# A change to a kernel

A Trainium2 kernel in raw Bass. Each change is traced through the code before it is run; then its result is given, and at the end why.

## The inputs

From the reference program:

~~~python
kernel_name = 'mk_conv_seq_d4_conv_nchw192_r2_d48526'
~~~

The reference program's inputs, by name, type and shape:

~~~text
x: float32 [4, 96, 64, 64]
L0_conv_norm_w: float32 [96]
L0_conv_norm_b: float32 [96]
L0_conv_w_in: float32 [192, 96]
L0_conv_ssm_in_w: float32 [192, 96]
L0_conv_x_proj_w: float32 [4, 24, 96]
L0_conv_dt_w: float32 [4, 96, 8]
L0_conv_dt_b: float32 [4, 96]
L0_conv_A_logs: float32 [384, 8]
L0_conv_Ds: float32 [384]
L0_conv_out_norm_w: float32 [96]
L0_conv_out_norm_b: float32 [96]
L0_conv_ssm_out_w: float32 [96, 96]
L0_conv_w_out: float32 [96, 96]
L1_conv_norm1_g: float32 [96]
L1_conv_norm1_b: float32 [96]
L1_conv_w_sed: float32 [16, 96, 96]
L1_conv_proj_w: float32 [96, 96]
L1_conv_proj_b: float32 [96]
L1_conv_norm2_g: float32 [96]
L1_conv_norm2_b: float32 [96]
L1_conv_fc1_w: float32 [96, 384]
L1_conv_fc1_b: float32 [384]
L1_conv_fc2_w: float32 [384, 96]
L1_conv_fc2_b: float32 [96]
L2_conv_bn_gamma: float32 [96]
L2_conv_bn_beta: float32 [96]
L2_conv_qkv_w: float32 [288, 96]
L2_conv_qkv_b: float32 [288]
L2_conv_dm_w: float32 [49, 32, 7, 7]
L2_conv_dm_b: float32 [49]
L2_conv_rel_bias: float32 [49, 6]
L2_conv_proj_w: float32 [96, 96]
L2_conv_proj_b: float32 [96]
L2_conv_c1_w: float32 [384, 96]
L2_conv_c1_b: float32 [384]
L2_conv_c2_w: float32 [96, 384]
L2_conv_c2_b: float32 [96]
L3_conv_x_proj_weight: float32 [4, 38, 96]
L3_conv_dt_projs_weight: float32 [4, 96, 6]
L3_conv_dt_projs_bias: float32 [4, 96]
L3_conv_A_logs: float32 [384, 16]
L3_conv_Ds: float32 [384]
L3_conv_ln_g: float32 [1, 96, 1, 1]
L3_conv_ln_b: float32 [1, 96, 1, 1]
~~~

## The kernel

This version passes the check below. Parts that the changes do not touch are left out, as marked.

~~~python
from contextlib import ExitStack
import numpy as np
import concourse.bass as bass
from concourse import mybir
ALU = mybir.AluOpType
ACT = mybir.ActivationFunctionType
AX_X = mybir.AxisListType.X
F32 = mybir.dt.float32
F32R = mybir.dt.float32r
HL = ("high", "low")
LN_EXP = "natural_log_exp_and_others"
B, C, H, W = 4, 96, 64, 64
HW = H * W
T = B * HW
N = 512
TILES = T // N
EPS = 1e-5
VAR_SCALE = 2.0 ** -12
# ... lines 19 to 25 stand in the diff
        sem = lambda name: ctx.enter_context(nc.semaphore(name))
        center = sb("l0_center", [C, C])
        mean_w = sb("l0_mean_w", [C, C])
        w_in1 = sb("l0_w_in1", [C, C])
        ssm_in = sb("l0_ssm_in", [C, 2 * C])
# ... lines 31 to 68 stand in the diff
            "centered", "squared", "var", "lnvar", "rstd", "normed", "xn"))
# ... lines 70 to 93 stand in the diff
                sp_.dma_start(dst, src).then_inc(s_w, 16)
            for b in range(B):
                sp_.dma_start(X[:, b * HW:(b + 1) * HW], x[b]).then_inc(s_x[b], 16)
        @block.tensor
        def _(pe):
            pe.wait_ge(s_w, 16 * len(weights))
            pe.matmul(banks[0:C, 0, 0:2 * C], w_in1[:], ssm_in[:], start=True, stop=True).then_inc(s_setup, 1)
# ... lines 101 to 107 stand in the diff
                    pe.wait_ge(s_y, n - SLOTS + 1)
                    mm = pe.matmul(p_c[:, 0, :], center[:], a[:, n % SLOTS, :], start=True, stop=True)
                if n < TILES:
                    pe.wait_ge(s_x[n // (TILES // B)], 16)
# ... lines 112 to 144 stand in the diff
                pe.wait_ge(s_silu, m + 1)
                if m:
                    pe.wait_ge(s_lo, m)
                    pe.wait_ge(s_bcp, m)
                pe.matmul(p_bcd, w_bcd[:], a[:, m % SLOTS, :], start=True, stop=True).then_inc(s_bcd, 1)
# ... lines 150 to 187 stand in the diff
            all_steps(step, project)
        @block.scalar
        def _(act):
# ... lines 191 to 205 stand in the diff
                for j in range(GROUP):
                    m = GROUP * g + j
                    p_z, p_g, p_u = p_in[j % 2]
                    act.wait_ge(s_in, 3 * m + 1)
                    if m >= SLOTS:
# ... lines 211 to 263 stand in the diff
            dve.memset(bc_split[:].bitcast(F32), 0.0)
            dve.memset(eps[:, 1:2], 0.5 * float(np.log(VAR_SCALE)))
            dve.memset(eps[:, 0:1], EPS * VAR_SCALE).then_inc(s_const, 1)
            dve.wait_ge(s_setup, 1)
            dve.tensor_copy(w_u[:], banks[0:C, 0, 0:2 * C]).then_inc(s_setup_cp, 1)
# ... lines 269 to 275 stand in the diff
            def normalise(n):
                part = parts_of(n)
                dve.wait_ge(s_rstd, n + 1)
                if n:
                    dve.wait_ge(s_xn, min(n, TILES))
# ... lines 281 to 295 stand in the diff
            def rank_low(m):
                dve.wait_ge(s_hi, m + 1)
                dve.tensor_tensor(split[2 * KR:3 * KR, m % 2, :], p_bcd[0:KR], split[0:KR, m % 2, :],
                                  ALU.subtract).then_inc(s_lo, 1)
            def bc_product(m):
                dve.wait_ge(s_bs, m + 1)
                if m:
                    dve.wait_ge(s_blo, m)
                dve.tensor_tensor(bcp[:], p_bcd[96:128], bs[96:128], ALU.mult).then_inc(s_bcp, 1)
# ... lines 305 to 401 stand in the diff
    xp = w["L0_conv_x_proj_w"]
    per_direction = lambda a: np.reshape(a, (K, C)).T
    rank = xp[:, :R].reshape(K * R, C).T
    b_rows, c_rows = (xp[:, R + j * S:R + (j + 1) * S].reshape(K * S, C).T for j in range(2))
    dt_rank = np.zeros((K, R, K, C), np.float32)
    pick = np.zeros((3, K, S, K, C), np.float32)
    for k in range(K):
        dt_rank[k, :, k] = w["L0_conv_dt_w"][k].T
        pick[0:2, k, :, k] = 1
    return {
        "center": np.eye(C, dtype=np.float32) - np.float32(1 / C),
        "mean_w": np.full((C, C), 1 / C, np.float32),
        "w_in1": w["L0_conv_w_in"][:C],
# ... lines 415 to 427 stand in the diff
        if len(a) == 1:
            return a
        h = len(a) // 2
        return np.concatenate([conj(a[:h]), -a[h:]])
    def mult(a, b):
        if len(a) == 1:
            return a * b
        h = len(a) // 2
        a1, a2, b1, b2 = a[:h], a[h:], b[:h], b[h:]
        return np.concatenate([mult(a1, b1) - mult(conj(b2), a2), mult(b2, a1) + mult(a2, conj(b1))])
    eye = np.eye(16, dtype=np.float32)
    return [[int(mult(eye[i], eye[i ^ k])[k]) for k in range(16)] for i in range(16)]
def sedenion_block(nc, w, X):
    P = 16
    HALVES = T // P // N
    HT = TILES // HALVES
# ... lines 444 to 447 left out
    with ExitStack() as ctx:
        sb = lambda name, shape, dt=F32: ctx.enter_context(nc.sbuf_tensor(name, shape, dt))
        sem = lambda name: ctx.enter_context(nc.semaphore(name))
# ... lines 451 to 458 left out
        cols = sb("l1_cols", [C, 6])
        fc1_b = sb("l1_fc1_b", [128, FB])
        eps = sb("l1_eps", [C, 2])
        s_w, s_const = sem("l1_weights"), sem("l1_constants")
        a_sems = [sem("l1a_" + n) for n in ("xc", "xsq", "var", "lnvar", "rstd", "xhat", "normed", "xn_high", "xn_low",
                                            "weights_high")]
        b_sems = [sem("l1b_" + n) for n in ("y", "gelu_y", "projected", "x1_written", "xc", "xsq", "var", "lnvar",
                                            "rstd", "xhat", "h_in", "fc1", "gelu_h", "fc2", "x_written",
                                            "h_in_high", "h_in_low", "h_high", "h_low")]
        for half in range(HALVES):
            with ExitStack() as part:
                sb = lambda name, shape, dt=F32: part.enter_context(nc.sbuf_tensor(name, shape, dt))
                ps = lambda name, shape: part.enter_context(nc.psum_tensor(name, shape, F32))
                if half == 0:
# ... lines 473 to 475 left out
                    weights = [(center[:], w["center"]), (mean_w[:], w["mean_w"]), (cols[:], w["cols"]),
# ... lines 477 to 508 left out
                    def step(t, q, ahead):
                        if ahead >= 3:
                            center_tile(t + 3, (q + 3) % DEPTH)
                        if ahead >= 1:
                            var_tile(t + 1, (q + 1) % DEPTH)
# ... lines 514 to 520 left out
                def _(act):
# ... lines 522 to 524 left out
                    def step(t, q, ahead):
                        if ahead >= 2:
                            square_tile(t + 2, (q + 2) % DEPTH)
                        act.wait_ge(s_var, t + 1)
                        act.activation(rstd[:, q, :], p_var[q][:], ACT.Ln, bias=eps[:, 0:1], scale=VAR_SCALE).then_inc(s_lnv, 1)
                        act.wait_ge(s_lnv, t + 1)
                        act.activation(rstd[:, q, :], rstd[:, q, :], ACT.Exp, bias=eps[:, 1:2], scale=-0.5).then_inc(s_rstd, 1)
                    act.preload_act_table_set(LN_EXP)
                    act.wait_ge(s_const, 1)
# ... lines 534 to 542 left out
                def _(dve):
                    def step(t, q, ahead):
                        dve.wait_ge(s_rstd, t + 1)
                        dve.tensor_tensor(xhat[:, q % 2, :], p_xc[q][:], rstd[:, q, :], ALU.mult).then_inc(s_xhat, 1)
                        dve.wait_ge(s_xhat, t + 1 + XHAT0)
                        dve.wait_ge(s_lo, rows * (t - 1) + LO0)
                        dve.tensor_scalar(normed[:, q % 2, :], xhat[:, q % 2, :], cols[:, 0:1], cols[:, 1:2],
                                          ALU.mult, ALU.add).then_inc(s_normed, 1)
                        dve.wait_ge(s_normed, t + 1)
                        for v in range(rows):
                            dve.tensor_copy(by_place(xn[0], rows * (t - half * HT) + v), tokens(q, v)).then_inc(s_hi, 1)
                    if half == 0:
                        dve.sem_inc(s_xhat, XHAT0)
                        dve.memset(eps[:, 1:2], 0.5 * float(np.log(VAR_SCALE)))
                        dve.memset(eps[:, 0:1], EPS * VAR_SCALE).then_inc(s_const, 1)
# ... lines 558 to 561 left out
                        dve.tensor_scalar(w_neg[0][:], w_pos[0][:], -1.0, None, ALU.mult).then_inc(s_const, 1)
                    all_tiles(dve, step)
                @block.gpsimd
                def _(pool):
                    def step(t, q, ahead):
                        for v in range(rows):
                            pool.wait_ge(s_hi, rows * t + v + 1)
                            pool.nop(nofuse=True)
                            pool.tensor_tensor(by_place(xn[1], rows * (t - half * HT) + v), tokens(q, v),
                                               by_place(xn[0], rows * (t - half * HT) + v), ALU.subtract).then_inc(s_lo, 1)
                    if half == 0:
# ... lines 573 to 575 left out
                        for low, full, high in ((w_pos[1], w_sed, w_pos[0]), (w_neg[1], w_pos[0], w_sed),
                                                (w_fc1[1], fc1, w_fc1[0]), (w_fc2[1], fc2, w_fc2[0])):
                            pool.tensor_tensor(low[:], full[:], high[:], ALU.subtract)
                    all_tiles(pool, step)
            with ExitStack() as part:
                sb = lambda name, shape, dt=F32: part.enter_context(nc.sbuf_tensor(name, shape, dt))
                ps = lambda name, shape: part.enter_context(nc.psum_tensor(name, shape, F32))
# ... lines 583 to 595 left out
                (s_y, s_gy, s_pr, s_x1, s_xc, s_xsq, s_var, s_lnv, s_rstd, s_xhat, s_hin, s_fc1, s_h, s_fc2, s_out,
# ... lines 597 to 599 left out
                def _(pe):
# ... lines 601 to 604 left out
                    def product(k, i):
                        weight = w_pos if SIGNS[i][k] > 0 else w_neg
                        mm = three_passes(p_y[k % 2][:], [part[:, i ^ k, :] for part in weight],
                                          [part[:, i, :] for part in xn], i == 0, i == P - 1)
                        if i == P - 1:
                            mm.then_inc(s_y, 1)
                    def project(tile):
                        pe.wait_ge(s_gy, tile + 1)
                        pe.wait_ge(s_out, tile - 1 + OUT0)
                        pe.matmul(p_x1[:], w_proj[:], act_y[:], start=True, stop=True).then_inc(s_pr, 1)
                    def centered(tile, par):
                        pe.wait_ge(s_x1, tile + 1)
                        pe.matmul(p_xc[:], center[:], x1[:, par, :], start=True, stop=True).then_inc(s_xc, 1)
                    def variance(tile):
                        pe.wait_ge(s_xsq, tile + 1)
                        pe.matmul(p_var[:], mean_w[:], xsq[:], start=True, stop=True).then_inc(s_var, 1)
# ... lines 621 to 625 left out
                    def mlp_out(tile):
                        for f in range(FB):
                            pe.wait_ge(s_h_lo, FB * tile + f + 1)
                            mm = three_passes(p_out[:], [part[:, f, :] for part in w_fc2],
                                              [part[:, f, :] for part in h_hl], f == 0, f == FB - 1)
                        mm.then_inc(s_fc2, 1)
                    for k in range(P + 2):
                        before, before2 = half * P + k - 1, half * P + k - 2
                        for i in range(P):
                            if k < P:
                                product(k, i)
                            if 0 < k <= P:
                                if i == 1:
                                    project(before)
                                if i == 6:
                                    centered(before, (k - 1) % 2)
# ... lines 642 to 668 left out
                def _(dve):
# ... lines 670 to 681 left out
                    def normalise(tile):
                        dve.wait_ge(s_rstd, tile + 1)
                        dve.tensor_tensor(h_in[:], p_xc[:], rstd[:], ALU.mult).then_inc(s_xhat, 1)
                        dve.wait_ge(s_xhat, tile + 1)
                        dve.tensor_scalar(h_in[:], h_in[:], cols[:, 3:4], cols[:, 4:5],
                                          ALU.mult, ALU.add).then_inc(s_hin, 1)
                        dve.wait_ge(s_hin, tile + 1)
                        dve.tensor_copy(h_in_hl[0][:], h_in[:]).then_inc(s_in_hi, 1)
                    def write_x(k, tile):
                        dve.wait_ge(s_fc2, tile + 1)
                        dve.scalar_tensor_tensor(x_place(k), as_x(p_out[:]), cols[:, 5:6], as_x(x1[:, k % 2, :]),
                                                 ALU.add, ALU.add).then_inc(s_out, 1)
# ... lines 694 to 727 left out
HEADS, HD, WIN = 6, 16, 7
# ... lines 729 to 737 left out
def attention_qkv(nc, w, X, qkv_d, v_d, x_d):
    QK = 2
    with ExitStack() as ctx:
        sb = lambda name, shape, dt=F32: ctx.enter_context(nc.sbuf_tensor(name, shape, dt))
        ps = lambda name, shape: ctx.enter_context(nc.psum_tensor(name, shape, F32))
        sem = lambda name: ctx.enter_context(nc.semaphore(name))
        w_qkv = sb("l2a_w_qkv", [C, 3, C])
        cols = sb("l2a_cols", [C, 8])
        stats = sb("l2a_stats", [C, TILES, 6])
        moments = sb("l2a_moments", [C, 2])
        bias = sb("l2a_bias", [C, 3])
# ... lines 749 to 758 left out
        s_xn, s_mm, s_qk, s_hi, s_lo, s_v = (sem("l2a_" + n) for n in (
# ... lines 760 to 797 left out
        def _(pe):
            def qkv(t, par, first=False):
# ... lines 800 to 803 left out
                for g in range(3):
                    mm = pe.matmul(p_qkv[par][g][:], w_qkv[:, g, :], xn[:, par, :], start=True, stop=True)
# ... lines 806 to 891 left out
def attention_heads(nc, w, qkv_d, v_d, o_d):
    SHIFTS, GROUPS = 4, 2
    CH = 2 * HD
    CP = 8
    HALVES = 2
    HP_PAIRS = PAIRS // HALVES
    CHUNKS = HP_PAIRS // CP
# ... lines 899 to 919 left out
    with ExitStack() as ctx:
        sb = lambda name, shape, dt=F32: ctx.enter_context(nc.sbuf_tensor(name, shape, dt))
        ps = lambda name, shape: ctx.enter_context(nc.psum_tensor(name, shape, F32))
        sem = lambda name: ctx.enter_context(nc.semaphore(name))
# ... lines 924 to 941 left out
        s_w, s_o = sem("l2b_weights"), sem("l2b_o_stored")
        s_img = [sem(f"l2b_img{i}_loaded") for i in range(2)]
        s_v = [sem(f"l2b_v{i}_loaded") for i in range(2)]
        s_bias, s_this, s_conv, s_log, s_turn, s_peak, s_sub, s_exp = (sem("l2b_" + n) for n in (
            "bias", "this_bias", "conv", "logits", "turned", "peak", "shifted", "exp"))
        s_tot, s_rcp, s_vcp, s_pp, s_pv, s_sum, s_osum = (sem("l2b_" + n) for n in (
# ... lines 948 to 1027 left out
        def _(pe):
            def conv(j, n, first=False):
# ... lines 1030 to 1036 left out
                for at, (w_part, x_part, g, dx) in enumerate(passes):
                    row = 2 * CP * ch + SHIFTS * g
                    mm = pe.matmul(p_conv[n % 2][:], w_conv[w_part][:, g, dx, :],
# ... lines 1040 to 1042 left out
            def turn(j, half, g, first=False):
                if not first:
                    pe.wait_ge(s_sub, j * TURNS + max(g - 2, 0))
                for x in range(XT):
                    mm = pe.transpose(p_turn[g % 3][:, x].rearrange("q r t -> q (r t)"),
# ... lines 1048 to 1060 left out
        def _(act):
            def bias(j, head):
# ... lines 1063 to 1172 left out
        def _(pool):
            def scale(j, half):
# ... lines 1175 to 1198 left out
def attention_out(nc, w, X, o_d, x_d):
# ... lines 1200 to 1203 left out
    with ExitStack() as ctx:
        sb = lambda name, shape, dt=F32: ctx.enter_context(nc.sbuf_tensor(name, shape, dt))
        ps = lambda name, shape: ctx.enter_context(nc.psum_tensor(name, shape, F32))
        sem = lambda name: ctx.enter_context(nc.semaphore(name))
# ... lines 1208 to 1213 left out
        cols = sb("l2c_cols", [C, 2])
# ... lines 1215 to 1223 left out
        s_pr, s_x1, s_x1_hi, s_x1_lo, s_c1, s_h, s_h_hi, s_h_lo, s_c2, s_out = (sem("l2c_" + n) for n in (
# ... lines 1225 to 1246 left out
        def _(pe):
# ... lines 1248 to 1251 left out
            def step(t, q, project, mlp_in, mlp_out, load, image):
# ... lines 1253 to 1269 left out
                if mlp_out:
                    pe.wait_ge(s_out, t - 1 + OUT0)
                    for f in range(FB):
                        pe.wait_ge(s_h_lo, FB * t + f + 1 + HLO0)
                        mm = three_passes(p_out[par][:], [part[:, f, :] for part in w_c2],
# ... lines 1275 to 1283 left out
            def step(t, q, project, mlp_in, mlp_out, load, image):
                if mlp_in:
                    for f in range(FB):
                        act.wait_ge(s_c1, FB * (t + 1) + f + 1 + C10)
                        act.wait_ge(s_h_lo, FB * (t - 1) + f + 1 + HLO0)
                        act.activation(h[:, 1 - q % 2, f, :], p_h[f][:], ACT.Gelu, bias=c1_b[:, f:f + 1]).then_inc(s_h, 1)
# ... lines 1290 to 1329 left out
            def step(t, q, project, mlp_in, mlp_out, load, image):
                par = q % 2
                if project:
                    pool.wait_ge(s_x1_hi, t + 3)
                    pool.tensor_tensor(x1_hl[1][:, par, :], x1[:, (q + 2) % KEEP, :], x1_hl[0][:, par, :], ALU.subtract).then_inc(s_x1_lo, 1)
                if mlp_in:
                    for f in range(FB):
                        pool.wait_ge(s_h_hi, FB * (t + 1) + f + 1)
                        pool.tensor_tensor(h_hl[1][:, 1 - par, f, :], h[:, 1 - par, f, :], h_hl[0][:, 1 - par, f, :],
                                           ALU.subtract).then_inc(s_h_lo, 1)
            pool.sem_inc(s_h_lo, HLO0)
            all_tiles(pool, step)
def local_attention_layout(w):
# ... lines 1343 to 1346 left out
    scale = np.where(is_q, np.float32(HD ** -0.5), np.float32(1)).astype(np.float32)
# ... lines 1348 to 1354 left out
    return {
# ... lines 1356 to 1359 left out
        "dm_b": np.tile(g["dm_b"], 2)[:, None],
        "rel_b": np.tile(g["rel_bias"], (2, 1)),
# ... lines 1362 to 1367 left out
def selective_scan(nc, w, X, du_d):
    K, S, R, DL = 4, 16, 6, 8
    G = C // DL
    Q = 48
    PARTS = C // Q
    CHUNKS = HW // N
# ... lines 1374 to 1379 left out
    BUS = 3
    RING = 8
    ON_POOL = (5, 11)
# ... lines 1383 to 1385 left out
    GRP = [(i % YT) * YJ + i // YT for i in range(G)]
    with ExitStack() as ctx:
        sb = lambda name, shape, dt=F32: ctx.enter_context(nc.sbuf_tensor(name, shape, dt))
        ps = lambda name, shape: ctx.enter_context(nc.psum_tensor(name, shape, F32))
        sem = lambda name: ctx.enter_context(nc.semaphore(name))
        xp_dt = sb("l3_xp_dt", [R, K, C])
        dt_w = sb("l3_dt_w", [R, K, C])
        w_dt = sb("l3_w_dt", [C, K, C])
        w_rep = sb("l3_w_rep", [C, K, 2, 128])
        pick = sb("l3_pick", [C, Q // DL, 128], F32R)
# ... lines 1396 to 1401 left out
        cols = sb("l3_cols", [C, 2 * K])
        d_sum = sb("l3_d_sum", [C, 1])
# ... lines 1404 to 1425 left out
        p_bc = ps("l3_p_bc", [128, N])
        s_w, s_setup, s_setup_cp, s_a, s_xt = (sem("l3_" + n) for n in (
            "weights", "setup_mm", "setup_copied", "a", "xt_written"))
        s_dt, s_abs, s_relu, s_exp, s_onee, s_kept, s_log = (sem("l3_" + n) for n in (
            "dt_mm", "dt_abs", "dt_relu", "dt_exp", "one_plus_e", "e_kept", "log_of_one_plus_e"))
# ... lines 1431 to 1437 left out
        s_rep, s_da, s_bu, s_h, s_hc, s_ymm, s_ysum, s_y = (sem("l3_" + n) for n in (
            "delta_replicated", "da", "bu", "h", "hc", "y_triple", "y_whole", "y_taken"))
# ... lines 1440 to 1517 left out
            def step(n, par, more):
                for i in range(RING, G):
                    replicate_du(n, par, i)
                if more:
                    sp_.wait_ge(s_rep, G * n)
                    sp_.nop(nofuse=True)
                    restack(n + 1, 1 - par)
                    store_du(n + 1, 1 - par)
                    for i in range(RING):
                        replicate_du(n + 1, 1 - par, i)
# ... lines 1528 to 1544 left out
            def dt_mm(m, b, k, c, copied):
                pe.wait_ge(s_lo, m + LO0)
                pe.nop(nofuse=True)
                pe.wait_ge(s_ccp, copied + CCP0)
                pe.nop(nofuse=True)
                pe.matmul(p_bc[0:C, :], w_dt[:, k, :], u_of(b, k, c), start=True, stop=True).then_inc(s_dt, 1)
# ... lines 1551 to 1696 left out
            def b_copy(m, par):
                act.wait_ge(s_b, m + 1)
                act.nop(nofuse=True)
                act.wait_ge(s_pbu, len(ON_POOL) * m + PBU0)
                act.nop(nofuse=True)
                act.activation(b_sb[:], p_b[par][:], ACT.Copy).then_inc(s_bcp, 1)
# ... lines 1703 to 1797 left out
            def step(b, n, k, c, par, n1, n2, before):
                if k == 0 and isinstance(c, int) and c == CHUNKS - 1:
                    pool.wait_ge(s_xt, CHUNKS * b + CHUNKS)
                    pool.nop(nofuse=True)
                for i in range(G):
                    if i + BU_AHEAD in ON_POOL:
                        times_b(n, i + BU_AHEAD, par)
                    if n1 and i == 2:
                        delta_u(n + 1, *n1)
                    times_c(n, i, par)
# ... lines 1808 to 1846 left out
            def step(b, n, k, c, par, n1, n2, before):
                for i in range(G):
                    if i < G - 1 and i + 1 not in ON_POOL:
                        times_b(n, i + 1, par)
                    if i == G - 1 and n1:
                        times_b(n + 1, 0, 1 - par)
                    scan(n, k, c, i, par)
# ... lines 1854 to 1856 left out
def channel_norm_out(nc, w, X, out):
    DEPTH = 4
    ST = 2 * N
    with ExitStack() as ctx:
        sb = lambda name, shape, dt=F32: ctx.enter_context(nc.sbuf_tensor(name, shape, dt))
        ps = lambda name, shape: ctx.enter_context(nc.psum_tensor(name, shape, F32))
        sem = lambda name: ctx.enter_context(nc.semaphore(name))
        center = sb("l3n_center", [C, C])
        mean_w = sb("l3n_mean_w", [C, C])
        cols = sb("l3n_cols", [C, 2])
# ... lines 1867 to 1873 left out
        s_w, s_const, s_xc, s_xsq, s_var, s_lnv, s_rstd, s_xhat, s_res = (sem("l3n_" + n) for n in (
            "weights", "constants", "xc", "xsq", "var", "lnvar", "rstd", "xhat", "result"))
# ... lines 1876 to 1906 left out
            def step(t, q, ahead):
                if ahead >= 3:
                    center_tile(t + 3, (q + 3) % DEPTH)
                if ahead >= 1:
                    var_tile(t + 1, (q + 1) % DEPTH)
# ... lines 1912 to 1921 left out
            def step(t, q, ahead):
                if ahead >= 2:
                    square_tile(t + 2, (q + 2) % DEPTH)
                act.wait_ge(s_var, t + 1)
                act.activation(rstd[:, q, :], p_var[q][:], ACT.Ln, bias=eps[:, 0:1], scale=WIDE_VAR_SCALE).then_inc(s_lnv, 1)
                act.wait_ge(s_lnv, t + 1)
                act.activation(rstd[:, q, :], rstd[:, q, :], ACT.Exp, bias=eps[:, 1:2], scale=-0.5).then_inc(s_rstd, 1)
# ... lines 1929 to 1935 left out
            def step(t, q, ahead):
                dve.wait_ge(s_rstd, t + 1)
                dve.tensor_tensor(xhat[:, q % 2, :], p_xc[q][:], rstd[:, q, :], ALU.mult).then_inc(s_xhat, 1)
                dve.wait_ge(s_xhat, t + 1 + XHAT0)
                if q % 2 == 0:
                    dve.wait_ge(s_store[q // 2], 4 * (t - q) + STORE0)
                dve.tensor_scalar(result[:, q // 2, q % 2 * N:(q % 2 + 1) * N], xhat[:, q % 2, :],
                                  cols[:, 0:1], cols[:, 1:2], ALU.mult, ALU.add).then_inc(s_res, 1)
# ... lines 1944 to 1950 left out
def selective_scan_layout(w):
    g = {n[len("L3_conv_"):]: a for n, a in w.items() if n.startswith("L3_conv_")}
    K, S, R, DL, Q = 4, 16, 6, 8, 48
    G = C // DL
    xp = g["x_proj_weight"]
    bc = xp[:, R:].reshape(K, 2, S, 1, C)
    pick = np.zeros((C // Q, Q, Q // DL, S, DL), np.float32)
# ... lines 1958 to 1989 left out
def build(nc, x, w, out):
# ... lines 1991 to 1995 left out
    with ExitStack() as ctx:
        X = ctx.enter_context(nc.sbuf_tensor("x_front", [C, T], F32))
# ... lines 1998 to 2015 left out
        return nc.dram_tensor(name, a.shape, mybir.dt.from_np(a.dtype), kind="ExternalInput").ap()
# ... lines 2017 to 2023 left out
~~~

## The check

Each version is built for the chip and then run in the instruction-level simulator with its race detector on. The run must end, and the outputs must be finite and agree with the reference within bounds. A version can fail by a data race, a semaphore race, a deadlock, NaN or inf, wrong values, a read of memory that it has not written, or a refusal by the build. The simulator fills memory that was never written with NaN and refuses most reads of bytes that still belong to an earlier tile.

## Change 1, to the kernel above

~~~diff
--- before.py
+++ after.py
@@ -19,7 +19,8 @@
 WIDE_VAR_SCALE = 2.0 ** -46
 def gated_ssm_block(nc, x, w, X):
     K, S, R = 4, 8, 8
-    GROUP, SLOTS = 4, 8
+    CHUNKS = K * C // 128
+    GROUP, SLOTS, GATE_SLOTS = 4, 8, 10
     KR, KS = K * R, K * S
     with ExitStack() as ctx:
         sb = lambda name, shape, dt=F32: ctx.enter_context(nc.sbuf_tensor(name, shape, dt))
@@ -31,38 +32,38 @@
         w_u = sb("l0_w_u", [C, 2 * C])
         w_g = sb("l0_w_g", [C, C])
         w_bcd = sb("l0_w_bcd", [C, 128])
-        w_dt = sb("l0_w_dt", [3 * KR, K, C], F32R)
-        pick = sb("l0_pick", [3 * KS, K, C], F32R)
+        w_dt = sb("l0_w_dt", [3 * KR, CHUNKS, 128], F32R)
+        pick = sb("l0_pick", [3 * KS, CHUNKS, 128], F32R)
+        fold = sb("l0_fold", [128, CHUNKS, C])
         w_so = sb("l0_w_so", [C, C])
         w_o = sb("l0_w_o", [C, C])
-        cols = sb("l0_cols", [C, 12])
+        cols = sb("l0_cols", [C, 8])
+        dt_bias = sb("l0_dt_bias", [128, CHUNKS])
         d_sum = sb("l0_d_sum", [C, 1])
         eps = sb("l0_eps", [C, 2])
         a = sb("l0_a", [C, SLOTS, N])
         z = sb("l0_z", [C, SLOTS, N])
-        sg = sb("l0_sg", [C, SLOTS, N])
+        sg = sb("l0_sg", [C, GATE_SLOTS, N])
         sq = sb("l0_sq", [C, 2, N])
         rstd = sb("l0_rstd", [C, 2, N])
         nrm = sb("l0_nrm", [C, 2, N])
-        yz = sb("l0_yz", [C, N])
+        yz = sb("l0_yz", [C, 2, N])
         sgated = sb("l0_sgated", [C, N])
         split = sb("l0_split", [3 * KR, 2, N], F32R)
         bs = sb("l0_bs", [128, N])
         bcp = sb("l0_bcp", [KS, N])
         bc_split = sb("l0_bc_split", [3 * KS, 2, N], F32R)
-        log_part = sb("l0_log_part", [C, K, N])
-        dt = sb("l0_dt", [C, 2, K, N])
-        gain = sb("l0_gain", [C, K, N])
-        half_sum = sb("l0_half_sum", [C, 2, N])
-        whole_sum = sb("l0_whole_sum", [C, 2, N])
-        dt_full = gain[0:3 * KR, 0, 0:K * C].rearrange("p (k c) -> p k c", k=K)
-        pick_full = gain[0:3 * KS, 1, 0:K * C].rearrange("p (k c) -> p k c", k=K)
+        log_part = sb("l0_log_part", [128, CHUNKS, N])
+        dt = sb("l0_dt", [128, 2, CHUNKS, N])
+        gain = sb("l0_gain", [128, CHUNKS, N])
+        dt_full = gain[0:3 * KR, 0, 0:CHUNKS * 128].rearrange("p (k c) -> p k c", k=CHUNKS)
+        pick_full = gain[0:3 * KS, 1, 0:CHUNKS * 128].rearrange("p (k c) -> p k c", k=CHUNKS)
         banks = ctx.enter_context(nc.psum_tensor("l0_p", [128, 8, N], F32))
         p_c, p_v = banks[0:C, 0:2, :], banks[0:C, 2:4, :]
         p_s, p_o = banks[0:C, 2, :], banks[0:C, 3, :]
         p_in = [[banks[0:C, i, :] for i in which] for which in ((0, 1, 2), (3, 4, 5))]
-        p_dt = [banks[0:C, 4 + i, :] for i in range(2)]
-        p_bcd, p_bc = banks[:, 6, :], banks[0:C, 7, :]
+        p_chunk = [banks[:, 4 + i, :] for i in range(CHUNKS)]
+        p_sum, p_bcd = banks[0:C, 4, :], banks[:, 7, :]
         s_w, s_x = sem("l0_weights"), [sem(f"l0_x{b}_loaded") for b in range(B)]
         s_setup, s_setup_cp, s_const = sem("l0_setup_mm"), sem("l0_setup_copied"), sem("l0_constants")
         s_c, s_sq, s_v, s_ln, s_rstd, s_nrm, s_xn = (sem("l0_" + n) for n in (
@@ -70,24 +71,25 @@
         s_in, s_z, s_silu = sem("l0_in_mm"), sem("l0_z_and_gate"), sem("l0_xss")
         s_bcd, s_hi, s_lo, s_bs, s_bcp, s_bhi, s_blo = (sem("l0_" + n) for n in (
             "bcd_mm", "rank_high", "rank_low", "b_copied", "bc_product", "bc_high", "bc_low"))
-        s_dtm, s_abs, s_exp, s_log, s_mx, s_dt, s_bcm, s_gain, s_sum, s_y = (sem("l0_" + n) for n in (
-            "dt_mm", "dt_abs", "dt_exp", "dt_log", "dt_relu", "dt", "bc_mm", "gain", "gain_sums", "y"))
+        s_dtm, s_relu, s_abs, s_exp, s_log, s_dt, s_bcm, s_gain, s_sum, s_y = (sem("l0_" + n) for n in (
+            "dt_mm", "dt_relu", "dt_abs", "dt_exp", "dt_log", "dt", "bc_mm", "gain", "gain_sums", "y"))
         s_ya, s_yz, s_s, s_sgd, s_o, s_out = (sem("l0_" + n) for n in (
             "y_affine", "y_times_z", "s_mm", "s_gated", "o_mm", "x_written"))
         block = ctx.enter_context(nc.Block())
         weights = [(center[:], w["center"]), (mean_w[:], w["mean_w"]), (w_in1[:], w["w_in1"]),
                    (ssm_in[:], w["ssm_in_T"]), (w_g[:], w["w_g_T"]), (w_bcd[:], w["w_bcd_T"]),
-                   (dt_full, w["dt_rank"]), (pick_full, w["pick"]),
-                   (w_so[:], w["ssm_out_T"]), (w_o[:], w["w_out_T"]), (cols[:], w["cols"])]
+                   (dt_full, w["dt_rank"]), (pick_full, w["pick"]), (fold[:], w["fold"]),
+                   (w_so[:], w["ssm_out_T"]), (w_o[:], w["w_out_T"]), (cols[:], w["cols"]),
+                   (dt_bias[:], w["dt_bias"])]
         def tile(m):
             return slice(m * N, (m + 1) * N)
         def parts_of(n):
             return slice(0 if n >= SLOTS else 1, 2 if n < TILES else 1)
         def all_steps(step, silu_group):
-            for t in range(-2, TILES + 2):
+            for t in range(-2, TILES + 3):
                 if t % GROUP == GROUP - 2 and t + 2 < TILES:
                     silu_group((t + 2) // GROUP)
-                step(t, t >= 0 and t < TILES, t + 1 >= 0 and t + 1 < TILES, t + 2 < TILES, t >= 2)
+                step(t, 0 <= t < TILES, 0 <= t + 1 < TILES, t + 2 < TILES, t + 6 < TILES + SLOTS, t >= 3)
         @block.sync
         def _(sp_):
             for dst, src in weights:
@@ -101,7 +103,7 @@
             pe.wait_ge(s_setup_cp, 3)
             def centered(n):
                 if n >= GROUP and n % GROUP == 0 and n <= TILES:
-                    pe.wait_ge(s_silu, n)
+                    pe.wait_ge(s_silu, n - 1)
                 elif n:
                     pe.wait_ge(s_nrm, n)
                 if n >= SLOTS:
@@ -112,33 +114,29 @@
                     mm = pe.matmul(p_c[:, 1, :], center[:], X[:, tile(n)], start=True, stop=True)
                 mm.then_inc(s_c, 1)
             def variance(n):
+                if n >= GROUP and n % GROUP == 0 and n <= TILES:
+                    pe.wait_ge(s_silu, n)
+                if n > SLOTS + 1:
+                    pe.wait_ge(s_sgd, n - SLOTS - 1)
+                    pe.wait_ge(s_out, n - SLOTS - 1)
                 pe.wait_ge(s_sq, n + 1)
-                if n > SLOTS:
-                    pe.wait_ge(s_sgd, n - SLOTS)
-                    pe.wait_ge(s_out, n - SLOTS)
                 for part in range(*parts_of(n).indices(2)):
                     mm = pe.matmul(p_v[:, part, :], mean_w[:], sq[:, part, :], start=True, stop=True)
                 mm.then_inc(s_v, 1)
-            def s_mm(m):
-                pe.wait_ge(s_yz, m + 1)
-                pe.matmul(p_s, w_so[:], yz[:], start=True, stop=True).then_inc(s_s, 1)
-            def o_mm(m):
-                pe.wait_ge(s_sgd, m + 1)
-                pe.matmul(p_o, w_o[:], sgated[:], start=True, stop=True).then_inc(s_o, 1)
             def project(g):
                 for j in range(GROUP):
                     m = GROUP * g + j
-                    pe.wait_ge(s_xn, m + 1)
                     if j == 0:
                         pe.wait_ge(s_nrm, m + GROUP)
                         if g > 1:
-                            pe.wait_ge(s_sgd, m - GROUP)
+                            pe.wait_ge(s_sgd, m - GROUP - 1)
                     elif j == 1 and g:
                         if g > 1:
-                            pe.wait_ge(s_out, GROUP * g - GROUP)
-                        pe.wait_ge(s_mx, K * (GROUP * g - 1))
+                            pe.wait_ge(s_out, GROUP * g - GROUP - 1)
+                        pe.wait_ge(s_y, GROUP * g - 2)
                     elif j >= 2:
                         pe.wait_ge(s_silu, m - 1)
+                    pe.wait_ge(s_xn, m + 1)
                     for out, weight in zip(p_in[j % 2], (w_u[:, C:2 * C], w_g[:], w_u[:, 0:C])):
                         pe.matmul(out, weight, a[:, m % SLOTS, :], start=True, stop=True).then_inc(s_in, 1)
             def bcd(m):
@@ -150,38 +148,54 @@
             def dt_mm(m, k):
                 if k == 0:
                     pe.wait_ge(s_lo, m + 1)
-                if m or k >= 2:
-                    pe.wait_ge(s_mx, K * m + k - 1)
-                pe.matmul(p_dt[k % 2], w_dt[:, k, :], split[:, m % 2, :], start=True, stop=True).then_inc(s_dtm, 1)
+                    if m >= 2:
+                        pe.wait_ge(s_y, m - 1)
+                    if m > 0 and m % GROUP == GROUP - 1 and m + 5 <= TILES:
+                        pe.wait_ge(s_silu, m + 5)
+                pe.matmul(p_chunk[k], w_dt[:, k, :], split[:, m % 2, :], start=True, stop=True).then_inc(s_dtm, 1)
             def bc_mm(m, k):
                 if k == 0:
                     pe.wait_ge(s_blo, m + 1)
-                if m or k:
-                    pe.wait_ge(s_gain, K * m + k)
-                pe.matmul(p_bc, pick[:, k, :], bc_split[:, m % 2, :], start=True, stop=True).then_inc(s_bcm, 1)
-            def step(t, of_t, of_next, of_second, gated):
-                centered(t + 6)
-                if of_t:
-                    bc_mm(t, 0)
+                if m + 1 < TILES:
+                    pe.wait_ge(s_abs, CHUNKS * (m + 1) + k + 1)
+                elif k == 0:
+                    pe.wait_ge(s_y, m)
+                pe.matmul(p_chunk[k], pick[:, k, :], bc_split[:, m % 2, :], start=True, stop=True).then_inc(s_bcm, 1)
+            def sum_mm(m):
+                for k in range(CHUNKS):
+                    pe.wait_ge(s_gain, CHUNKS * m + k + 1)
+                    mm = pe.matmul(p_sum, fold[:, k, :], gain[:, k, :], start=k == 0, stop=k == CHUNKS - 1)
+                mm.then_inc(s_sum, 1)
+            def s_mm(m):
+                pe.wait_ge(s_yz, m + 1)
+                if m < TILES - 1:
+                    pe.wait_ge(s_ln, m + 10)
+                else:
+                    pe.wait_ge(s_sgd, m)
+                    pe.wait_ge(s_out, m)
+                pe.matmul(p_s, w_so[:], yz[:, m % 2, :], start=True, stop=True).then_inc(s_s, 1)
+            def o_mm(m):
+                pe.wait_ge(s_sgd, m + 1)
+                pe.matmul(p_o, w_o[:], sgated[:], start=True, stop=True).then_inc(s_o, 1)
+            def step(t, of_t, of_next, of_second, norms, gated):
+                if norms:
+                    centered(t + 6)
                 if of_next:
-                    dt_mm(t + 1, 0)
-                    dt_mm(t + 1, 1)
-                if of_t:
-                    bc_mm(t, 1)
-                variance(t + 6)
-                if of_next:
-                    dt_mm(t + 1, 2)
-                    dt_mm(t + 1, 3)
-                if of_t:
-                    bc_mm(t, 2)
-                if gated:
-                    s_mm(t - 2)
+                    for k in range(CHUNKS):
+                        dt_mm(t + 1, k)
                 if of_second:
                     bcd(t + 2)
+                if norms:
+                    variance(t + 6)
                 if of_t:
-                    bc_mm(t, 3)
+                    for k in range(CHUNKS):
+                        bc_mm(t, k)
                 if gated:
-                    o_mm(t - 2)
+                    s_mm(t - 3)
+                if of_t:
+                    sum_mm(t)
+                if gated:
+                    o_mm(t - 3)
             for n in range(GROUP):
                 centered(n)
                 variance(n)
@@ -191,15 +205,15 @@
             def square(n):
                 part = parts_of(n)
                 act.wait_ge(s_c, n + 1)
-                if n:
-                    act.wait_ge(s_v, n)
                 act.activation(sq[:, part], p_c[:, part], ACT.Square).then_inc(s_sq, 1)
-            def inverse_std(n):
+            def var_ln(n):
                 part = parts_of(n)
                 act.wait_ge(s_v, n + 1)
                 if n:
                     act.wait_ge(s_nrm, n)
                 act.activation(rstd[:, part], p_v[:, part], ACT.Ln, bias=eps[:, 0:1], scale=VAR_SCALE).then_inc(s_ln, 1)
+            def var_exp(n):
+                part = parts_of(n)
                 act.wait_ge(s_ln, n + 1)
                 act.activation(rstd[:, part], rstd[:, part], ACT.Exp, bias=eps[:, 1:2], scale=-0.5).then_inc(s_rstd, 1)
             def silus(g):
@@ -211,53 +225,56 @@
                         act.wait_ge(s_yz, m - SLOTS + 1)
                     act.activation(z[:, m % SLOTS, :], p_z, ACT.Silu).then_inc(s_z, 1)
                     act.wait_ge(s_in, 3 * m + 2)
-                    if m >= SLOTS:
-                        act.wait_ge(s_sgd, m - SLOTS + 1)
-                    act.activation(sg[:, m % SLOTS, :], p_g, ACT.Silu).then_inc(s_z, 1)
+                    if m >= GATE_SLOTS:
+                        act.wait_ge(s_sgd, m - GATE_SLOTS + 1)
+                    act.activation(sg[:, m % GATE_SLOTS, :], p_g, ACT.Silu).then_inc(s_z, 1)
                     act.wait_ge(s_in, 3 * m + 3)
                     act.activation(a[:, m % SLOTS, :], p_u, ACT.Silu).then_inc(s_silu, 1)
                 act.preload_act_table_set(LN_EXP)
-            def rank_high_and_b(m):
+            def rank_high(m):
                 act.wait_ge(s_bcd, m + 1)
                 if m >= 2:
-                    act.wait_ge(s_dtm, K * (m - 1))
+                    act.wait_ge(s_dtm, CHUNKS * (m - 1))
                 act.activation(split[0:2 * KR, m % 2, :], p_bcd[0:2 * KR], ACT.Copy).then_inc(s_hi, 1)
+            def b_copy(m):
+                act.wait_ge(s_bcd, m + 1)
                 if m:
                     act.wait_ge(s_bcp, m)
                 act.activation(bs[96:128], p_bcd[64:96], ACT.Copy).then_inc(s_bs, 1)
             def dt_abs(m, k):
-                act.wait_ge(s_dtm, K * m + k + 1)
+                act.wait_ge(s_relu, CHUNKS * m + k + 1)
                 if m:
-                    act.wait_ge(s_dt, 2 * (m - 1) + k // 2 + 1)
-                act.activation(log_part[:, k, :], p_dt[k % 2], ACT.Abs, bias=cols[:, 4 + k:5 + k]).then_inc(s_abs, 1)
-            def dt_exp(m, half):
-                act.wait_ge(s_abs, K * m + 2 * half + 2)
-                of = log_part[:, 2 * half:2 * half + 2, :]
-                act.activation(of, of, ACT.Exp, scale=-1.0).then_inc(s_exp, 1)
-            def dt_log(m, half):
-                act.wait_ge(s_exp, 2 * m + half + 1)
-                of = log_part[:, 2 * half:2 * half + 2, :]
-                act.activation(of, of, ACT.Ln, bias=1.0).then_inc(s_log, 1)
-            def step(t, of_t, of_next, of_second, gated):
-                square(t + 6)
+                    act.wait_ge(s_dt, CHUNKS * (m - 1) + k + 1)
+                act.activation(log_part[:, k, :], p_chunk[k], ACT.Abs, bias=dt_bias[:, k:k + 1]).then_inc(s_abs, 1)
+            def dt_exp(m):
+                act.wait_ge(s_abs, CHUNKS * (m + 1))
+                act.activation(log_part[:], log_part[:], ACT.Exp, scale=-1.0).then_inc(s_exp, 1)
+            def dt_log(m):
+                act.wait_ge(s_exp, m + 1)
+                act.activation(log_part[:], log_part[:], ACT.Ln, bias=1.0).then_inc(s_log, 1)
+            def step(t, of_t, of_next, of_second, norms, gated):
+                if norms:
+                    square(t + 6)
                 if of_next:
-                    dt_abs(t + 1, 0)
-                    dt_abs(t + 1, 1)
-                    dt_exp(t + 1, 0)
-                inverse_std(t + 6)
+                    for k in range(CHUNKS):
+                        dt_abs(t + 1, k)
+                if norms:
+                    var_ln(t + 6)
                 if of_next:
-                    dt_abs(t + 1, 2)
-                    dt_abs(t + 1, 3)
-                    dt_log(t + 1, 0)
-                    dt_exp(t + 1, 1)
-                    dt_log(t + 1, 1)
+                    dt_exp(t + 1)
+                if norms:
+                    var_exp(t + 6)
                 if of_second:
-                    rank_high_and_b(t + 2)
+                    rank_high(t + 2)
+                    b_copy(t + 2)
+                if of_next:
+                    dt_log(t + 1)
             act.preload_act_table_set(LN_EXP)
             act.wait_ge(s_const, 1)
             for n in range(GROUP):
                 square(n)
-                inverse_std(n)
+                var_ln(n)
+                var_exp(n)
             all_steps(step, silus)
         @block.vector
         def _(dve):
@@ -269,7 +286,7 @@
             dve.wait_ge(s_w, 16 * len(weights))
             dve.tensor_copy(pick[:], pick_full).then_inc(s_setup_cp, 1)
             dve.tensor_copy(w_dt[:], dt_full).then_inc(s_const, 1)
-            dve.tensor_reduce(d_sum[:], cols[:, 8:12], AX_X, ALU.add).then_inc(s_const, 1)
+            dve.tensor_reduce(d_sum[:], cols[:, 4:8], AX_X, ALU.add).then_inc(s_const, 1)
             dve.wait_ge(s_const, 3)
             dve.tensor_tensor(w_dt[KR:2 * KR], dt_full[KR:2 * KR], w_dt[KR:2 * KR], ALU.subtract).then_inc(s_setup_cp, 1)
             dve.wait_ge(s_setup_cp, 3)
@@ -281,15 +298,11 @@
                 if n > SLOTS:
                     dve.wait_ge(s_ya, n - SLOTS)
                 dve.tensor_tensor(nrm[:, part], p_c[:, part], rstd[:, part], ALU.mult).then_inc(s_nrm, 1)
-            def times_z(m):
-                dve.wait_ge(s_ya, m + 1)
-                dve.wait_ge(s_z, 2 * m + 1)
-                dve.tensor_tensor(yz[:], yz[:], z[:, m % SLOTS, :], ALU.mult).then_inc(s_yz, 1)
             def gate(m):
                 dve.wait_ge(s_s, m + 1)
                 if m:
                     dve.wait_ge(s_o, m)
-                dve.tensor_tensor(sgated[:], p_s, sg[:, m % SLOTS, :], ALU.mult).then_inc(s_sgd, 1)
+                dve.tensor_tensor(sgated[:], p_s, sg[:, m % GATE_SLOTS, :], ALU.mult).then_inc(s_sgd, 1)
             def write_x(m):
                 dve.wait_ge(s_o, m + 1)
                 dve.tensor_tensor(X[:, tile(m)], p_o, X[:, tile(m)], ALU.add).then_inc(s_out, 1)
@@ -305,97 +318,85 @@
             def bc_high(m):
                 dve.wait_ge(s_bcp, m + 1)
                 if m >= 2:
-                    dve.wait_ge(s_bcm, K * (m - 1))
+                    dve.wait_ge(s_bcm, CHUNKS * (m - 1))
                 dve.tensor_copy(bc_split[0:KS, m % 2, :], bcp[:]).then_inc(s_bhi, 1)
             def bc_low(m):
                 dve.wait_ge(s_bhi, m + 1)
                 dve.tensor_tensor(bc_split[KS:2 * KS, m % 2, :], bcp[:], bc_split[0:KS, m % 2, :], ALU.subtract).then_inc(s_blo, 1)
             def relu(m, k):
-                dve.wait_ge(s_abs, K * m + k + 1)
+                dve.wait_ge(s_dtm, CHUNKS * m + k + 1)
                 if m >= 2:
-                    dve.wait_ge(s_gain, K * (m - 2) + k + 1)
-                dve.tensor_scalar(dt[:, m % 2, k, :], p_dt[k % 2], cols[:, 4 + k:5 + k], 0.0, ALU.add, ALU.max).then_inc(s_mx, 1)
+                    dve.wait_ge(s_gain, CHUNKS * (m - 2) + k + 1)
+                dve.tensor_scalar(dt[:, m % 2, k, :], p_chunk[k], dt_bias[:, k:k + 1], 0.0, ALU.add, ALU.max).then_inc(s_relu, 1)
             def gains(m, k):
-                dve.wait_ge(s_bcm, K * m + k + 1)
-                dve.wait_ge(s_dt, 2 * m + k // 2 + 1)
+                dve.wait_ge(s_bcm, CHUNKS * m + k + 1)
+                dve.wait_ge(s_dt, CHUNKS * m + k + 1)
                 if m:
-                    dve.wait_ge(s_sum, 3 * (m - 1) + 1 + k // 2)
-                dve.tensor_tensor(gain[:, k, :], p_bc, dt[:, m % 2, k, :], ALU.mult).then_inc(s_gain, 1)
+                    dve.wait_ge(s_sum, m)
+                dve.tensor_tensor(gain[:, k, :], p_chunk[k], dt[:, m % 2, k, :], ALU.mult).then_inc(s_gain, 1)
             def y_of(m):
-                dve.wait_ge(s_sum, 3 * m + 3)
-                dve.scalar_tensor_tensor(a[:, m % SLOTS, :], whole_sum[:, m % 2, :], d_sum[:], a[:, m % SLOTS, :],
+                dve.wait_ge(s_sum, m + 1)
+                dve.scalar_tensor_tensor(a[:, m % SLOTS, :], p_sum, d_sum[:], a[:, m % SLOTS, :],
                                          ALU.add, ALU.mult).then_inc(s_y, 1)
-            def step(t, of_t, of_next, of_second, gated):
-                if of_t:
-                    gains(t, 0)
+            def step(t, of_t, of_next, of_second, norms, gated):
                 if of_next:
+                    for k in range(CHUNKS):
+                        relu(t + 1, k)
                     bc_high(t + 1)
                 if of_t:
-                    gains(t, 1)
+                    for k in range(CHUNKS):
+                        gains(t, k)
+                if gated:
+                    gate(t - 3)
                 if of_next:
-                    relu(t + 1, 0)
                     bc_low(t + 1)
-                    relu(t + 1, 1)
-                normalise(t + 6)
-                if of_next:
-                    relu(t + 1, 2)
-                    relu(t + 1, 3)
-                if of_t:
-                    gains(t, 2)
-                if t >= 1 and t <= TILES:
-                    y_of(t - 1)
-                if gated:
-                    times_z(t - 2)
-                if of_t:
-                    gains(t, 3)
-                if gated:
-                    gate(t - 2)
+                if norms:
+                    normalise(t + 6)
                 if of_second:
                     rank_low(t + 2)
+                if of_t:
+                    y_of(t)
+                if of_second:
                     bc_product(t + 2)
                 if gated:
-                    write_x(t - 2)
+                    write_x(t - 3)
             for n in range(GROUP):
                 normalise(n)
             all_steps(step, lambda g: None)
         @block.gpsimd
         def _(pool):
-            def affine(n):
+            def affine_x(n):
                 pool.wait_ge(s_nrm, n + 1)
-                if n < TILES:
-                    pool.tensor_scalar(a[:, n % SLOTS, :], nrm[:, 1, :], cols[:, 0:1], cols[:, 1:2],
-                                       ALU.mult, ALU.add).then_inc(s_xn, 1)
-                if n >= SLOTS:
-                    if n > SLOTS:
-                        pool.wait_ge(s_s, n - SLOTS)
-                    pool.tensor_scalar(yz[:], nrm[:, 0, :], cols[:, 2:3], cols[:, 3:4], ALU.mult, ALU.add).then_inc(s_ya, 1)
-            def add_log(m, half):
-                pool.wait_ge(s_log, 2 * m + half + 1)
-                pool.wait_ge(s_mx, K * m + 2 * half + 2)
-                of = dt[:, m % 2, 2 * half:2 * half + 2, :]
-                pool.tensor_tensor(of, of, log_part[:, 2 * half:2 * half + 2, :], ALU.add).then_inc(s_dt, 1)
-            def add_gains(m, part):
-                if m:
-                    pool.wait_ge(s_sum, 3 * m)
-                pool.wait_ge(s_gain, K * m + 2 * part + 2)
-                pool.tensor_tensor(half_sum[:, part, :], gain[:, 2 * part, :], gain[:, 2 * part + 1, :],
-                                   ALU.add).then_inc(s_sum, 1)
-            def step(t, of_t, of_next, of_second, gated):
-                if of_t:
-                    add_gains(t, 0)
-                affine(t + 6)
+                pool.tensor_scalar(a[:, n % SLOTS, :], nrm[:, 1, :], cols[:, 0:1], cols[:, 1:2],
+                                   ALU.mult, ALU.add).then_inc(s_xn, 1)
+            def affine_y(m):
+                pool.wait_ge(s_nrm, m + SLOTS + 1)
+                if m >= 2:
+                    pool.wait_ge(s_s, m - 1)
+                pool.tensor_scalar(yz[:, m % 2, :], nrm[:, 0, :], cols[:, 2:3], cols[:, 3:4], ALU.mult, ALU.add).then_inc(s_ya, 1)
+            def times_z(m):
+                pool.wait_ge(s_ya, m + 1)
+                pool.wait_ge(s_z, 2 * m + 1)
+                pool.tensor_tensor(yz[:, m % 2, :], yz[:, m % 2, :], z[:, m % SLOTS, :], ALU.mult).then_inc(s_yz, 1)
+            def add_log(m, k):
+                pool.wait_ge(s_log, m + 1)
+                of = dt[:, m % 2, k, :]
+                pool.tensor_tensor(of, of, log_part[:, k, :], ALU.add).then_inc(s_dt, 1)
+            def step(t, of_t, of_next, of_second, norms, gated):
+                y_norm = norms and t >= 2
+                if t + 6 < TILES:
+                    affine_x(t + 6)
+                if y_norm:
+                    affine_y(t - 2)
                 if of_next:
                     add_log(t + 1, 0)
-                if of_t:
-                    add_gains(t, 1)
-                    pool.wait_ge(s_sum, 3 * t + 2)
-                    if t >= 2:
-                        pool.wait_ge(s_y, t - 1)
-                    pool.tensor_tensor(whole_sum[:, t % 2, :], half_sum[:, 0, :], half_sum[:, 1, :], ALU.add).then_inc(s_sum, 1)
+                    add_log(t + 1, 1)
+                if y_norm:
+                    times_z(t - 2)
                 if of_next:
-                    add_log(t + 1, 1)
+                    add_log(t + 1, 2)
             for n in range(GROUP):
-                affine(n)
+                affine_x(n)
             all_steps(step, lambda g: None)
 def gated_ssm_layout(w):
     K, S, R = 4, 8, 8
@@ -415,13 +416,15 @@
         "ssm_in_T": w["L0_conv_ssm_in_w"].T,
         "w_g_T": w["L0_conv_w_in"][C:].T,
         "w_bcd_T": np.concatenate([rank, rank, b_rows, c_rows], 1),
-        "dt_rank": np.concatenate([dt_rank.reshape(K * R, K, C)] * 3),
-        "pick": pick.reshape(3 * K * S, K, C),
+        "dt_rank": np.concatenate([dt_rank.reshape(K * R, 3, 128)] * 3),
+        "pick": pick.reshape(3 * K * S, 3, 128),
+        "fold": np.tile(np.eye(C, dtype=np.float32), (K, 1)).reshape(3, 128, C).transpose(1, 0, 2),
         "ssm_out_T": w["L0_conv_ssm_out_w"].T,
         "w_out_T": w["L0_conv_w_out"].T,
         "cols": np.concatenate([w["L0_conv_norm_w"][:, None], w["L0_conv_norm_b"][:, None],
                                 w["L0_conv_out_norm_w"][:, None], w["L0_conv_out_norm_b"][:, None],
-                                per_direction(w["L0_conv_dt_b"]), per_direction(w["L0_conv_Ds"])], 1),
+                                per_direction(w["L0_conv_Ds"])], 1),
+        "dt_bias": np.reshape(w["L0_conv_dt_b"], (3, 128)).T,
     }
 def sedenion_signs():
     def conj(a):
~~~

### Trace

1. Hunks in order.
- Constants: `CHUNKS` = 4·96/128 = 3, `GATE_SLOTS` = 10.
- Buffers: `w_dt`, `pick` [96,3,128]; new `fold`, `dt_bias`; `cols` [96,8]; `sg` 10 slots; `yz` 2 slots; `log_part`, `dt`, `gain` on 128 partitions. Banks: `p_chunk` 4, 5, 6; `p_sum` 4; `p_bcd` 7; unchanged `p_c` 0-1, `p_v` 2-3, `p_s` 2, `p_o` 3, `p_in` (0,1,2), (3,4,5).
- `s_mx` becomes `s_relu`; 13 weight DMAs; steps t = -2..34; flags `norms` (t ≤ 33), `gated` (t ≥ 3).
- PE: new waits in `centered`, `variance`, `project`, `dt_mm`, `bc_mm`, `s_mm`; new `sum_mm`; new order.
- ACT: `square` loses `wait_ge(s_v, n)`; `var_ln`/`var_exp`, `rank_high`/`b_copy` split; `dt_abs` follows `relu`.
- DVE: `relu` first, `y_of` reads `p_sum`, `times_z` leaves.
- POOL: `affine_x`, `affine_y`, `times_z`, `add_log` per chunk; gain adds removed.
- Host: `dt_rank`, `pick` reshaped; `fold`, `dt_bias` new.

2. Space. Growth per partition: `sg` +4 KiB, `yz` +2, `fold` +1.1; shrinkage: `log_part` -2, `dt` -4, `gain` -2, the two sums -8. Net negative. Operands: POOL touches SBUF only; `gains`, `relu`, `y_of` each have one PSUM tensor input. `fold` and `dt_bias` are DMA-written; PE and DVE wait `s_w` for 13·16, and ACT reads `dt_bias` after `s_relu`.

3. Values. Flat row k·96+c goes to chunk j, partition p with index 128j+p in `dt_rank`, `pick`, `dt_bias` (reshape (3,128).T) and `fold` (tile, reshape, transpose gives fold[p,j,c] = 1 when (128j+p) mod 96 = c). All agree. `Ds` sits at `cols[:, 4:8]`, as read.

4. Schedule. TILES = 32. `project(g)` runs before step t = 4g-2. PE step t: centered(t+6), dt(t+1), bcd(t+2), variance(t+6), bc(t), s(t-3), sum(t), o(t-3).

5. Banks 4-6, `dt_mm(m)` in step m-1. Earlier readers: `gains(m-2)`, `y_of(m-2)`, both DVE in step m-2; `s_y ≥ m-1` is `y_of(m-2)`, which needed `s_sum`, which needed the gains. After `project`: m = 4g-1, m+5 = 4g+4 silus; g=1 gives m=3, 8; g=7 gives m=27, 32 ≤ 32. For g=0, dt(0) in step -1 follows `s_lo ≥ 1` ← `rank_high(0)`; bank 4, 5 readers of group 0 are m=1, 3. PE itself ran `variance(4)` in step -2 with `s_silu ≥ 4`. Closed.

6. `bc_mm(m,k)` overwrites chunk k after `s_abs ≥ 3(m+1)+k+1`, i.e. `dt_abs(m+1,k)`, which waited for `relu(m+1,k)`. For m=31, step 31 has no dt; `s_y ≥ 31` is `y_of(30)`. `sum_mm(m)` writes bank 4 after `gains(m,0)` read it. `relu` and `dt_abs` on one bank are serialised by `s_relu`.

7. `project(g)` banks. j=0, m=4g: banks 0-2; `s_nrm ≥ 4g+4` is normalise(4g+3) of step 4g-3; `s_sgd ≥ 4g-5` is gate(4g-6), the s of step 4g-3. For g=1 step 1 is ungated. `var_ln` precedes normalise through `s_rstd`. j=1: banks 3-5; `s_out ≥ 4g-5` likewise; `s_y ≥ 4g-2` is `y_of(4g-3)`. The slots of `a` for j: a written by `affine_x(m)`, `s_xn ≥ m+1`. The `s_nrm`, `s_sgd`, `s_out` and `s_y` counts land on the previous step.

8. `centered(n)` after `project`: n = 4g+4, `s_silu ≥ n-1` covers m = 4g+2 (j=2, banks 0-2). Banks 0-1 free; bank 3 (j=3) is covered in `variance` by `s_silu ≥ n`. Here the `elif` skips `s_nrm ≥ n`, but `project` j=0 waited for 4g+4 = n. For n=4, `project(0)` waits `s_nrm ≥ 4`. For n=36 the `elif` applies.

9. `variance(n)`, n=t+6: previous s, o are m = t-4 = n-10; count n-9 = n-SLOTS-1, from n=10 (m=0). Matches. Bank 2-3 read by `var_ln(n-1)`: `centered(n)` waited `s_nrm ≥ n`. `s_mm(m)` in step m+3 overwrites bank 2 after variance(m+9): `s_ln ≥ m+10`; m=30 gives 40, the total count (n=0..39). m=31 uses gate(30), write_x(30); `var_ln(39)` was seen at m=30. `o_mm(m)` follows it on PE, after gate(m).

10. Removed wait in `square`. Does `square(n)` overwrite `sq` while `variance(n-1)` reads? `s_c ≥ n+1` comes from `centered(n)`, issued after `s_nrm ≥ n` ← `s_rstd` ← `s_ln` ← `s_v ≥ n`. Ordered by the chain.

11. `a` slots. `affine_x(n)` writes slot n%8, read by `centered(n)` as y of n-8: ordered by `s_nrm ≥ n+1`. `silus` writes `a[m]` after `s_in ≥ 3m+3`. `y_of(m)` reads a[m] via sum ← gains ← bc ← `s_blo` ← bcd ← `s_silu`; it overwrites after `bcd(m)` read, same chain. `centered(n)` waits `s_y ≥ n-7`.

12. `nrm`. normalise(n) waits `s_xn ≥ min(n,32)` and `s_ya ≥ n-8`, i.e. `affine_y(n-9)`, which read normalise(n-1). `affine_y(m)` waits `s_nrm ≥ m+9`. Runs t=2..33 give m=0..31. Consistent.

13. `yz`, `z`, `sg`. `affine_y(m)` waits `s_s ≥ m-1`, s(m-2), whose `s_yz` wait covers `times_z(m-2)`. `silus(g)` m=4g+3 waits `s_yz ≥ 4g-4`, `times_z(4g-5)` in step 4g-3: earlier. `sg`: `s_sgd ≥ m-9` ≤ 4g-6, gate(4g-7) in step 4g-4. gate(m) reading sg[m]: `s_s` ← `s_yz` ← `s_ya` ← normalise(m+8) ← `s_y` ← silu(m), whose `s_in` wait follows; sg(m) precedes a(m) on ScalarE, a strict FIFO by the Trainium skill, PSUM page, and later `s_silu` counts are also seen.

14. `dt`, `log_part`. `add_log(m,k)` lost its relu wait; `s_log` ← `s_exp` ← `s_abs` ← `s_relu ≥ 3m+k+1` restores it. `dt_abs(m,k)` waits `add_log(m-1,k)`. `gains(m)` waits `s_sum ≥ m` before overwriting `gain`. `relu(m)` waits gains(m-2).

15. Bank 7. `rank_high`, `b_copy` (ACT) read; `rank_low(m)` (DVE) waits only `s_hi`, so it reads `p_bcd[0:32]` while `b_copy` reads `p_bcd[64:96]`: different quadrants, allowed by the skill's PSUM page. `bc_product` follows `s_bs`. `bcd(m)` waits `s_lo`, `s_bcp ≥ m`. `bc_product(m)` waits `s_blo ≥ m`, bc_low(m-1), earlier in the same DVE step. `rank_low(m)` writing `split`: `s_hi` ← `s_dtm`.

16. Deadlock within step t. PE centered(t+6) needs normalise(t+5), y(t-2): previous steps. dt(t+1) needs rank_low(t+1), previous step. DVE relu(t+1) ← dt. bc_high(t+1) ← `s_bcm ≥ 3t`, previous. ACT square, abs ← relu, add_log(t) previous. PE bcd(t+2): `s_bcp ≥ t+2`, previous. variance ← square. bc(t) ← abs, `s_blo ≥ t+1` from step t-1. gains(t) ← bc, add_log(t). s(t-3) ← `times_z(t-3)` of step t-1, `var_ln(t+6)`. gate ← s. normalise ← `var_exp` ← `dt_exp` ← abs; `s_ya ≥ t-2` from step t-1. rank_low ← rank_high. POOL: affine ← normalise, add_log ← `dt_log`. o ← gate; y ← sum. No cycle. At group steps, ACT `silus` needs `s_in`; `project` needs only step 4g-3 events, `s_xn ≥ 4g+4` from step 4g-3. Step 34: only s, o, gate, write_x of 31.

17. Same-engine neighbours. POOL `times_z(m-1)` against `affine_y(m)`: other slot. `gains(m,0)` reads bank 4 and `gains` 1, 2 other banks while `sum_mm` writes 4: no overlap. `gate(t-3)` on bank 2 against `var_ln`: ordered by step 9. The `s_w` wait covers the full count only.

18. Forecast. No fault was found. The riskiest accesses are the reuse of bank 4 by `p_sum`, closed by `pe.wait_ge(s_y, m - 1)` and `pe.wait_ge(s_gain, ...)`, and `square` without `s_v`, closed by the `s_nrm` chain. A pass is expected.

Verdict before the run: it passes the check (chance of passing: 80 in 100).

### Result

The version passed the check. It also gave the right result on a Trainium2 chip.

## Why change 1 passed

A near version failed with a data race:

~~~text
RaceCondition: Serialization hazard (Pool instruction with Q7 core 2 writing SBUF partitions 32-47 then Pool instruction with Q7 core 0 writing SBUF partitions 32-47): the earlier instruction is Pool instruction #10 and engine Pool is only synchronized with Pool instructions through #9 when the current instruction issues; two Q7 cores both reading, or both writing, the same 16 SBUF partitions at the same time can corrupt data and hang the Pool engine (seen on trn2 hardware). Make the Pool engine wait for the earlier instruction's completion before it issues the current one.
Earlier instruction:
[cut]
~~~

From that version to this one:

~~~diff
--- before.py
+++ after.py
@@ -321,4 +321,7 @@
                     dve.wait_ge(s_bcm, CHUNKS * (m - 1))
                 dve.tensor_copy(bc_split[0:KS, m % 2, :], bcp[:]).then_inc(s_bhi, 1)
+            def bc_low(m):
+                dve.wait_ge(s_bhi, m + 1)
+                dve.tensor_tensor(bc_split[KS:2 * KS, m % 2, :], bcp[:], bc_split[0:KS, m % 2, :], ALU.subtract).then_inc(s_blo, 1)
             def relu(m, k):
                 dve.wait_ge(s_dtm, CHUNKS * m + k + 1)
@@ -346,4 +349,6 @@
                 if gated:
                     gate(t - 3)
+                if of_next:
+                    bc_low(t + 1)
                 if norms:
                     normalise(t + 6)
@@ -374,7 +379,4 @@
                 pool.wait_ge(s_z, 2 * m + 1)
                 pool.tensor_tensor(yz[:, m % 2, :], yz[:, m % 2, :], z[:, m % SLOTS, :], ALU.mult).then_inc(s_yz, 1)
-            def bc_low(m):
-                pool.wait_ge(s_bhi, m + 1)
-                pool.tensor_tensor(bc_split[KS:2 * KS, m % 2, :], bcp[:], bc_split[0:KS, m % 2, :], ALU.subtract).then_inc(s_blo, 1)
             def add_log(m, k):
                 pool.wait_ge(s_log, m + 1)
@@ -383,6 +385,4 @@
             def step(t, of_t, of_next, of_second, norms, gated):
                 y_norm = norms and t >= 2
-                if of_next:
-                    bc_low(t + 1)
                 if t + 6 < TILES:
                     affine_x(t + 6)
~~~

Once the gain sums moved to `sum_mm`, Pool had room for more work, and the weak point was which ops went there. Each Pool op in this block (`affine_x`, `affine_y`, `times_z`, `add_log`) has all its operands starting at partition 0, so each 16-partition group keeps one Q7 core. `bc_low` does not fit that: it reads `bcp[:]` and `bc_split[0:KS, ...]` (partitions 0-31) and writes `bc_split[KS:2 * KS, ...]` (32-63). This version keeps it as `dve.tensor_tensor`.

The near version issued it as `pool.tensor_tensor` behind only `pool.wait_ge(s_bhi, m + 1)`. The message shows core 0 writing 32-47 after core 2 wrote them. The pair is likely `affine_x(4)` then `bc_low(0)`. The chain into `s_bhi ≥ 1` includes `s_xn ≥ 4`, from `normalise(4)`, but not `s_xn ≥ 5`.

The deciding rule comes from the message: two Q7 cores may not both write, or both read, the same 16 partitions without a completion wait. The Trainium skill, "GPSIMD Engine Reference", says consecutive Pool instructions are no barrier between cores. The near version on a chip: not run.

The trace in hindsight. One statement in step 16 is false: `project` does not need only step 4g-3 events, because for `j >= 2` it waits `pe.wait_ge(s_silu, m - 1)`, which `silus` of the same group raises. No cycle follows, since of this group's counts those need only the `s_in` of j = 0 and j = 1, and the `s_yz` and `s_sgd` that `silus` also waits for come from earlier steps. Steps 5 to 10 closed the PSUM reuse and the removed `s_v` wait, and step 16 closed deadlock.

The risk the near version exposed was not tested. Step 2 checked only that "POOL touches SBUF only", and step 17 compared slots. Neither compared the start partitions of Pool inputs and outputs.

Step 5 skipped m=1: `dt_mm(1, k)` overwrites banks read by `relu(0, k)` and `dt_abs(0, k)` with no `s_y` wait. It is closed by `s_lo ≥ 2` ← `rank_low(1)` ← `s_hi ≥ 2` ← `rank_high(1)`, which follows `dt_exp(0)` and its `s_abs ≥ 3` wait.

To carry over. When a change moves ops onto GpSimd, check that each op's inputs and output start at the same partition as those of the other Pool ops, here partition 0. An op with an operand that starts elsewhere needs a wait or an explicit drain between it and any other Pool op in which another Q7 core writes the same 16 partitions that it writes, or reads the same 16 that it reads, or it stays on another engine.
